# Last block's second layer norm split between GpSimd and VectorE, pair order swapped; more TensorE warm-up products; repair threshold of the chunk-start guess set to 2^-18

A Trainium2 kernel in raw Bass, reviewed for correctness before it was run.

## The reference

~~~python
import numpy as np
import jax
import jax.numpy as jnp
def _softmax(x, axis=-1):
    return jax.nn.softmax(x, axis=axis)
def _gelu(x):
    return jax.nn.gelu(x, approximate=True)
def _silu(x):
    return jax.nn.silu(x)
def _sigmoid(x):
    return jax.nn.sigmoid(x)
def _layernorm(x, axis=-1, eps=1e-05):
    m = jnp.mean(x, axis=axis, keepdims=True)
    v = jnp.var(x, axis=axis, keepdims=True)
    return (x - m) / jnp.sqrt(v + eps)
def _scatter_add(tgt, idx, src, axis=0):
    return tgt.at[idx].add(src)
def _segment_sum(src, seg, n):
    return jax.ops.segment_sum(src, seg, n)
kernel_name = 'mk_seq_postln_d1_jaxref_r4_c9e7ab'
def setup_inputs(seed: int=0):
    np.random.seed(seed)
    _w = jnp.asarray
    def _L0_attn_setup():
        import jax, jax.numpy as jnp
        import numpy as np
        B, T, D_MODEL, D_STATE = (8, 512, 256, 64)
        key = jax.random.key(seed)
        ks = jax.random.split(key, 11)
        def lecun(k, shape):
            fan_in = shape[0]
            return jax.random.normal(k, shape, jnp.float32) / jnp.sqrt(jnp.float32(fan_in))
        return {'x': jax.random.normal(ks[0], (B, T, D_MODEL), jnp.float32), 'W_in': lecun(ks[1], (D_MODEL, D_STATE)), 'b_in': jnp.zeros((D_STATE,), jnp.float32), 'W_gate': lecun(ks[2], (D_MODEL, D_MODEL)), 'b_gate': jnp.zeros((D_MODEL,), jnp.float32), 'A': lecun(ks[3], (D_STATE, D_STATE)), 'Bm': lecun(ks[4], (D_STATE, D_STATE)), 'C': lecun(ks[5], (D_MODEL, D_STATE)), 'D': lecun(ks[6], (D_MODEL, D_STATE)), 'W_out': lecun(ks[7], (D_MODEL, D_MODEL)), 'b_out': jnp.zeros((D_MODEL,), jnp.float32)}
    _L0_attn_in = _L0_attn_setup()
    def _L0_ffn_setup():
        import jax, jax.numpy as jnp
        import numpy as np
        def _binarize(w):
            alpha = jax.lax.stop_gradient(jnp.mean(jnp.abs(w), axis=1, keepdims=True))
            bw = alpha * jnp.sign(w)
            return w + jax.lax.stop_gradient(bw - w)
        key = jax.random.key(seed)
        k1, k2, k3, k4, k5 = jax.random.split(key, 5)
        D, H = (256, 1024)
        x = jax.random.normal(k1, (64, 196, D), dtype=jnp.float32)
        w1 = jax.random.normal(k2, (H, D), dtype=jnp.float32) * 0.02
        b1 = jax.random.normal(k3, (H,), dtype=jnp.float32) * 0.02
        w2 = jax.random.normal(k4, (D, H), dtype=jnp.float32) * 0.02
        b2 = jax.random.normal(k5, (D,), dtype=jnp.float32) * 0.02
        return {'x': x, 'w1': w1, 'b1': b1, 'w2': w2, 'b2': b2}
    _L0_ffn_in = _L0_ffn_setup()
    _d = {'L0_attn_x': _L0_attn_in['x'], 'L0_attn_W_in': _L0_attn_in['W_in'], 'L0_attn_b_in': _L0_attn_in['b_in'], 'L0_attn_W_gate': _L0_attn_in['W_gate'], 'L0_attn_b_gate': _L0_attn_in['b_gate'], 'L0_attn_A': _L0_attn_in['A'], 'L0_attn_Bm': _L0_attn_in['Bm'], 'L0_attn_C': _L0_attn_in['C'], 'L0_attn_D': _L0_attn_in['D'], 'L0_attn_W_out': _L0_attn_in['W_out'], 'L0_attn_b_out': _L0_attn_in['b_out'], 'L0_ffn_w1': _L0_ffn_in['w1'], 'L0_ffn_b1': _L0_ffn_in['b1'], 'L0_ffn_w2': _L0_ffn_in['w2'], 'L0_ffn_b2': _L0_ffn_in['b2']}
    _x0 = _d['L0_attn_x']
    _d['L0_attn_x'] = jax.random.normal(jax.random.fold_in(jax.random.key(seed), 1), (2, 4096, 256), dtype=_x0.dtype)
    del _x0
    return _d
def reference(L0_attn_x, L0_attn_W_in, L0_attn_b_in, L0_attn_W_gate, L0_attn_b_gate, L0_attn_A, L0_attn_Bm, L0_attn_C, L0_attn_D, L0_attn_W_out, L0_attn_b_out, L0_ffn_w1, L0_ffn_b1, L0_ffn_w2, L0_ffn_b2):
    def _L0_attn_ref(x, W_in, b_in, W_gate, b_gate, A, Bm, C, D, W_out, b_out):
        import jax, jax.numpy as jnp
        import numpy as np
        B, T, D_MODEL, D_STATE = (8, 512, 256, 64)
        b, t, d_model = x.shape
        d_state = A.shape[0]
        u = x @ W_in + b_in
        g = jax.nn.sigmoid(x @ W_gate + b_gate)
        u_seq = jnp.swapaxes(u, 0, 1)
        g_seq = jnp.swapaxes(g, 0, 1)
        x_seq = jnp.swapaxes(x, 0, 1)
        def step(h_prev, inputs):
            u_t, g_t, x_t = inputs
            h_t = jnp.tanh(h_prev @ A + u_t @ Bm)
            y_t = h_t @ C.T + u_t @ D.T
            y_t = g_t * y_t + (1.0 - g_t) * x_t
            return (h_t, y_t)
        h0 = jnp.zeros((b, d_state), x.dtype)
        _, ys = jax.lax.scan(step, h0, xs=(u_seq, g_seq, x_seq))
        ys = jnp.swapaxes(ys, 0, 1)
        return ys @ W_out + b_out + x
    def _L0_ffn_ref(x, w1, b1, w2, b2):
        import jax, jax.numpy as jnp
        import numpy as np
        def _binarize(w):
            alpha = jax.lax.stop_gradient(jnp.mean(jnp.abs(w), axis=1, keepdims=True))
            bw = alpha * jnp.sign(w)
            return w + jax.lax.stop_gradient(bw - w)
        bw1 = _binarize(w1)
        h = jnp.einsum('bsd,hd->bsh', x, bw1) + b1
        h = jax.nn.gelu(h, approximate=False)
        bw2 = _binarize(w2)
        out = jnp.einsum('bsh,dh->bsd', h, bw2) + b2
        return out
    x = L0_attn_x
    x = _layernorm(x + _L0_attn_ref(x, L0_attn_W_in, L0_attn_b_in, L0_attn_W_gate, L0_attn_b_gate, L0_attn_A, L0_attn_Bm, L0_attn_C, L0_attn_D, L0_attn_W_out, L0_attn_b_out), axis=-1)
    x = _layernorm(x + _L0_ffn_ref(x, L0_ffn_w1, L0_ffn_b1, L0_ffn_w2, L0_ffn_b2), axis=-1)
    return x
_drawn_inputs = setup_inputs
def setup_inputs(seed=0):
    import zlib
    import numpy as np
    out = dict(_drawn_inputs(seed))
    spreads = {'L0_attn_b_in': (0.0, 0.52), 'L0_attn_b_gate': (0.0, 0.727), 'L0_attn_b_out': (0.0, 0.1)}
    factors = {'L0_ffn_b1': 8.0, 'L0_ffn_b2': 2.923}
    for name, (base, spread) in spreads.items():
        noise = np.random.default_rng([zlib.crc32(name.encode()), seed]).standard_normal(out[name].shape)
        drawn = base * np.exp(spread * noise) if base else spread * noise
        out[name] = jnp.asarray(drawn.astype(out[name].dtype))
    for name, factor in factors.items():
        out[name] = (out[name] * factor).astype(out[name].dtype)
    return out
~~~

## The kernel before

This version passed the check below.

Parts that the change does not touch are left out, as marked.

~~~python
from contextlib import ExitStack
import concourse.bass as bass
from concourse import mybir
F32 = mybir.dt.float32
F16 = mybir.dt.float16
F32R = mybir.dt.float32r
I32 = mybir.dt.int32
ALU = mybir.AluOpType
ACT = mybir.ActivationFunctionType
AX = mybir.AxisListType
P = 128
STEPS = 4
RING = 3
WARM_UP = 6
WARM = 40
LN_EPS = 1e-5
GUESS_TOLERANCE = -1.0
X_SCALE = 1024.0
TOP = 2.0 ** 14
EXPONENT_BITS = 0x7F800000
def gated_rnn_ffn(nc, x, W_in, b_in, W_gate, b_gate, A, Bm, C, D, W_out, b_out, w1, b1, w2, b2, out):
    BATCH, T, DM = x.shape
    NS = A.shape[0]
    H = w1.shape[0]
    KD = DM // P
    HC = H // P
    CHUNKS = P // BATCH
    L = T // CHUNKS
    NB = L // STEPS
    N = STEPS * P
    T0 = L - WARM
    B0 = T0 // STEPS
    LATE = 5
    GATED = NB - LATE
    PREP = 10
    assert NS == 64 and KD == 2 and L % STEPS == 0 and T0 % STEPS == 0 and N == 512 and HC == 8
    assert (NB - 1 - B0) % RING == 0 and GATED == NB - B0 + 1
    x_rows = x.rearrange("b (c s) d -> (b c) s d", s=L)
    out_rows = out.rearrange("b (c s) d -> (b c) s d", s=L)
    with ExitStack() as ctx:
        def sb(name, shape, dt=F32):
            return ctx.enter_context(nc.sbuf_tensor(name, shape, dt))
        def sem(name):
            return ctx.enter_context(nc.semaphore(name))
        xT = sb("xT", [P, NB, KD, N])
        gT = sb("gT", [P, NB, KD, N])
        hu = sb("hu", [P, L + 1, P])
        w_in = sb("w_in", [P, KD, P])
        w_gate = sb("w_gate", [P, KD, DM])
        w_out_hi = sb("w_out_hi", [P, KD, DM], F32R)
# ... lines 51 to 68 left out
        with nc.sbuf_tensor("neg_w1", [P, HC, DM], F16) as neg_w1, nc.sbuf_tensor("x_load", [P, STEPS, DM], F32) as x_load:
# ... lines 70 to 74 left out
        hid = sb("hid", [P, 3, 2, N], F16)
        fin = sb("fin", [P, STEPS, DM])
        stats = sb("stats", [P, 2, STEPS, 6])
        moments = sb("moments", [P, 2, STEPS, 2])
        rstd = sb("rstd", [P, 2, STEPS])
        bank = [ctx.enter_context(nc.psum_tensor(f"bank{i}", [P, N], F32)) for i in range(8)]
# ... lines 81 to 130 left out
        s_xb = sem("x_plus_bias_ready")
        s_ln = sem("norm_chain")
        s_v1 = sem("first_variance_ready")
        s_rs1 = sem("first_rstd_ready")
        s_v2 = sem("second_variance_ready")
        s_rs2 = sem("second_rstd_ready")
        s_x1 = sem("x1_ready")
        s_x1t = sem("x1_transposed")
        s_xhi = sem("x1_hi_ready")
        s_xlo = sem("x1_lo_ready")
        s_x1b = sem("residual_ready")
        s_f1 = sem("hidden_product")
        s_gelu = sem("gelu_ready")
        s_hhi = sem("hidden_hi_ready")
        s_hlo = sem("hidden_lo_ready")
        s_f2 = sem("ffn_product")
        s_fin = sem("ffn_sum_ready")
        s_r2 = sem("ffn_residual_ready")
        s_or = sem("out_ready")
        s_st = sem("out_stored")
        def xrow_buf(slot):
            return gT[:, slot].rearrange("p k n -> p (k n)").rearrange("p (s d) -> p s d", d=DM)
        def rows_of(buf, n):
            return buf[:, n].rearrange("p k n -> p (k n)").rearrange("p (s d) -> p s d", d=DM)
        x1T = xT[:, :, :, :].rearrange("p b k n -> p b (k n)").bitcast(F16).rearrange(
            "p b (h s k r) -> p b h s k r", h=2, s=STEPS, k=KD)
        STAGED = 4
        w1_stage = gT[:, NB - 2:NB].rearrange("p b k n -> p (b k n)").rearrange("p (j d) -> p j d", d=DM)
        w2_stage = gT[:, NB - STAGED:NB - 2].rearrange("p b k n -> p (b k n)").rearrange("p (k h) -> p k h", k=KD)
        w1_sgn = hid[:, 0:2].rearrange("p a b n -> p (a b n)").rearrange("p (j d) -> p j d", d=DM)
        w2_sgn = g32[:, :, :].rearrange("p a n -> p (a n)").bitcast(F16).rearrange("p (k h) -> p k h", k=KD)
        neg_w2 = fin[:, :, :].rearrange("p a b -> p (a b)").bitcast(F16).rearrange("p (k h) -> p k h", k=KD)
        cd_stage = x1_rows[:, 0:1, :].rearrange("p a (k n) -> p (a k) n", k=KD)
        w_out_stage = x1_rows[:, 2:4, :]
        diag = x1_rows[:, 1:2, :].rearrange("p a (k n) -> p (a k) n", k=KD)
        end_state = hu[0:NS, L, :].rearrange("p (b c) -> p b c", b=BATCH)[:, :, 0:CHUNKS - 1]
        guess = hu[0:NS, 0, :].rearrange("p (b c) -> p b c", b=BATCH)[:, :, 1:CHUNKS]
        gap = x1_rows[0:NS, 0, 0:P - BATCH].rearrange("p (b c) -> p b c", b=BATCH)
        ones = x1_rows[:, 2, 0:P]
# ... lines 170 to 178 left out
        def apart(eng):
            eng.wait_ge(s_const, 3)
        block = ctx.enter_context(nc.Block())
        @block.sync
        def _(sp):
            for s in range(STEPS):
                sp.dma_start(xrow_buf(0)[:, s, :], x_rows[:, T0 + s, :]).then_inc(s_x0[s], 16)
            for o in range(1, RING):
                sp.dma_start(xrow_buf(o), x_rows[:, T0 + o * STEPS:T0 + (o + 1) * STEPS, :]).then_inc(s_xin[o], 16)
            with sp.Fori(0, (NB - 1 - B0) // RING - 1) as i:
                for q in range(RING):
                    sp.wait_ge(s_xt, i * (RING * STEPS) + (q + 1) * STEPS)
                    sp.dma_start(xrow_buf(q), x_rows[:, bass.ds(i * (RING * STEPS) + (T0 + (RING + q) * STEPS), STEPS), :]
                                 ).then_inc(s_xin[q], 16)
            for o in range(NB - B0 - 1, NB):
                block_o = (B0 + o) % NB
                sp.wait_ge(s_xt, (o - RING + 1) * STEPS)
                sp.dma_start(xrow_buf(o % RING), x_rows[:, block_o * STEPS:(block_o + 1) * STEPS, :]
                             ).then_inc(s_xin[o % RING], 16)
            sp.dma_start(w1_stage, w1.rearrange("(p j) d -> p j d", j=HC)).then_inc(s_w12, 16)
            sp.dma_start(w2_stage, w2.rearrange("(k p) h -> p k h", p=P)).then_inc(s_w12, 16)
            sp.dma_start(x_load[:, :, :], x_rows[:, 0:STEPS, :]).then_inc(s_xl, 16)
            for n in range(1, 4):
                sp.wait_ge(s_omm, n * 2)
                sp.dma_start(x_load[:, :, :], x_rows[:, n * STEPS:(n + 1) * STEPS, :]).then_inc(s_xl, 16)
            with sp.Fori(0, NB - 4) as i:
                sp.wait_ge(s_or, i + 1)
                sp.dma_start(out_rows[:, bass.ds(i * STEPS, STEPS), :], rows_of(gT, i)).then_inc(s_st, 16)
                sp.wait_ge(s_omm, i * 2 + 8)
                sp.dma_start(x_load[:, :, :], x_rows[:, bass.ds((i + 4) * STEPS, STEPS), :]).then_inc(s_xl, 16)
            for n in range(NB - 4, NB - 1):
                sp.wait_ge(s_or, n + 1)
                sp.dma_start(out_rows[:, n * STEPS:(n + 1) * STEPS, :], rows_of(gT, n)).then_inc(s_st, 16)
            for pair in range(2):
                sp.wait_ge(s_or, NB + pair)
                at = L - STEPS + 2 * pair
                sp.dma_start(out_rows[:, at:at + 2, :], rows_of(gT, NB - 1)[:, 2 * pair:2 * pair + 2, :]).then_inc(s_st, 16)
            sp.wait_ge(s_st, 16 * (NB + 1))
        @block.gpsimd
        def _(pool):
            pool.memset(ident[:, :], 0.0).then_inc(s_ident, 1)
            pool.memset(hu[0:NS, 0, :], 0.0).then_inc(s_h0, 1)
            pool.memset(hu[0:NS, T0, :], 0.0).then_inc(s_h, 1)
            pool.memset(w_in[:, :, 0:NS], 0.0).then_inc(s_h0, 1)
            pool.memset(neg_half[:, :], -0.5).then_inc(s_const, 1)
            pool.wait_ge(s_ident, 1)
            pool.affine_select(out=ident[:, :], in_=ident[:, :], compare_op=ALU.not_equal, fill=1.0, base=0,
                               pattern=[[-1, P]], channel_multiplier=1).then_inc(s_const, 1)
            pool.wait_ge(s_const, 2)
            pool.tensor_copy(ident16[:, :], ident[:, :]).then_inc(s_const, 1)
            pool.dma_start(cd_stage[:, :, 0:NS], C.rearrange("(k p) s -> p k s", p=P)).then_inc(s_wc, 16)
            pool.dma_start(cd_stage[:, :, NS:2 * NS], D.rearrange("(k p) s -> p k s", p=P)).then_inc(s_wc, 16)
            pool.dma_start(w_out_stage, W_out.rearrange("(k p) m -> p k m", p=P)).then_inc(s_wc, 16)
            pool.dma_start(b1_col[:, :], b1.rearrange("(p j) -> p j", j=HC)).then_inc(s_wc, 16)
            pool.dma_start(half_b_out[:, :], b_out.partition_broadcast(P)).then_inc(s_wc, 16)
            pool.dma_start(b2_row[:, :], b2.partition_broadcast(P)).then_inc(s_wc, 16)
            def align(n, steps):
                for step in steps:
                    apart(pool)
                    pool.wait_ge(s_shift, n * STEPS + step)
                    pool.tensor_copy(hu[0:NS, bass.ds(n * STEPS + step, 1), :],
                                     hu[0:NS, bass.ds(n * STEPS + step + 1, 1), :]).then_inc(s_shift, 1)
            def mix(n):
                for m in range(KD):
                    apart(pool)
                    pool.wait_ge(s_t, n * KD + m + 1)
                    pool.tensor_tensor(gT[:, n, m, :], gT[:, n, m, :], xT[:, n, m, :], ALU.subtract).then_inc(s_ys, 1)
            def add_bias(n):
                apart(pool)
                pool.wait_ge(s_xl, n * 16 + 16)
                pool.tensor_tensor(x1_rows[:, :, :], x_load[:, :, :],
                                   half_b_out[:, None, :].broadcast_to([P, STEPS, DM]), ALU.add).then_inc(s_xb, 1)
            def residual(n):
                apart(pool)
                pool.wait_ge(s_x1, n * 2 + 2)
                pool.tensor_tensor(rows_of(gT, n), x1_rows[:, :, :],
                                   b2_row[:, None, :].broadcast_to([P, STEPS, DM]), ALU.add).then_inc(s_x1b, 1)
            def second_sum(n):
                apart(pool)
                pool.wait_ge(s_fin, n * 2 + 2)
                pool.wait_ge(s_x1b, n + 1)
                pool.tensor_tensor(rows_of(gT, n), fin[:, :, :], rows_of(gT, n), ALU.add).then_inc(s_r2, 1)
            def first_rstd(n, pair):
                apart(pool)
# ... lines 263 to 265 left out
            def second_rstd(n):
                apart(pool)
                pool.wait_ge(s_v2, n + 1)
                pool.tensor_tensor(rstd[:, 1, :], rstd[:, 1, :], neg_half[:, :], ALU.pow).then_inc(s_rs2, 1)
            def iteration(n, stage_y, stage_a, final, align_next=True):
                if stage_y:
# ... lines 272 to 274 left out
                if stage_y and align_next:
                    align(n + 3, range(STEPS - 1))
                if stage_a:
                    first_rstd(n + 1, 0)
                if stage_y and align_next:
                    align(n + 3, (STEPS - 1,))
                if stage_a:
                    first_rstd(n + 1, 1)
                    residual(n + 1)
                if final:
                    second_rstd(n - 1)
                if stage_y:
                    apart(pool)
                    pool.wait_ge(s_x1t, n * 2 + 4)
                    pool.wait_ge(s_x1b, n + 2)
                    add_bias(n + 2)
            pool.wait_ge(s_const, 3)
            pool.wait_ge(s_done, 1)
            pool.wait_ge(s_hb, 1)
            add_bias(0)
            mix(0)
            for pair in range(2):
                first_rstd(0, pair)
            mix(1)
            pool.wait_ge(s_x1t, 2)
            pool.wait_ge(s_x1b, 1)
            add_bias(1)
            iteration(0, True, True, False)
            with pool.Fori(1, NB - 3) as i:
                iteration(i, True, True, True)
            iteration(NB - 3, True, True, True, align_next=False)
            iteration(NB - 2, False, True, True)
            iteration(NB - 1, False, False, True)
            for pair in range(2):
                tiles = slice(2 * pair, 2 * pair + 2)
                pool.wait_ge(s_v2, NB + pair)
                pool.tensor_tensor(rstd[:, 1, tiles], rstd[:, 1, tiles], neg_half[:, 0:2], ALU.pow).then_inc(s_rs2, 1)
        @block.scalar
        def _(act):
            act.dma_start(w_in[:, :, NS:P], W_in.rearrange("(k p) s -> p k s", p=P)).then_inc(s_win, 16)
            act.dma_start(b_in_col[NS:P, :], b_in.rearrange("(s a) -> s a", a=1)).then_inc(s_bin, 16)
            act.dma_start(w_rec[0:NS, :], A).then_inc(s_wrec, 16)
            act.dma_start(w_rec[NS:P, :], Bm).then_inc(s_wrec, 16)
            act.dma_start(w_gate[:, :, :], W_gate.rearrange("(k p) m -> p k m", p=P)).then_inc(s_wb, 16)
            act.dma_start(b_gate_col[:, :], b_gate.rearrange("(k p) -> p k", p=P),
                          allow_slow_non_contiguous=True).then_inc(s_wb, 16)
            act.wait_ge(s_const, 3)
            nc.scalar.activation(small[0:1, 28:29], ident[0:1, 0:1], ACT.Sigmoid)
            with act.Fori(B0, NB) as j:
                for s in range(STEPS):
                    act.wait_ge(s_scan, j * STEPS + (s + 1 - T0))
                    nc.scalar.activation(hu[0:NS, bass.ds(j * STEPS + s + 1, 1), :],
                                         bank[6 + s % 2][0:NS, None, 0:P], ACT.Tanh).then_inc(s_h, 1)
            def gate(j, m):
                act.wait_ge(s_gmm, j * KD + m + 1)
                nc.scalar.activation(gT[:, j, m, :], bank[m][:, :], ACT.Sigmoid,
                                     bias=b_gate_col[:, m:m + 1]).then_inc(s_g, 1)
            def sweep1_block(j, second, first):
                for s in range(STEPS):
                    act.wait_ge(s_scan, j * STEPS + (WARM + s + 1))
                    nc.scalar.activation(hu[0:NS, bass.ds(j * STEPS + s + 1, 1), :],
                                         bank[6 + s % 2][0:NS, None, 0:P], ACT.Tanh).then_inc(s_h, 1)
                    if s == 0 and second is not None:
                        gate(second, 1)
                    if s == 2 and first is not None:
                        gate(first, 0)
            act.wait_ge(s_wb, 32)
            with act.Fori(0, B0 - 1) as j:
                sweep1_block(j, None, None)
# ... lines 344 to 353 left out
            with act.If(differ):
                with act.Fori(0, CHUNKS) as r:
                    with act.Fori(0, L // 2) as j:
                        for s in range(2):
                            act.wait_ge(s_rscan, r * L + j * 2 + s + 1)
                            nc.scalar.activation(hu[0:NS, bass.ds(j * 2 + s + 1, 1), :],
                                                 bank[6 + s][0:NS, None, 0:P], ACT.Tanh).then_inc(s_rh, 1)
            def ys_high(n, m, first=False):
                act.wait_ge(s_ys, n * KD + m + 1)
                if m == 0 and not first:
                    act.wait_ge(s_omm, n * 2)
                nc.scalar.activation(ys_hi[:, m, :], gT[:, n, m, :], ACT.Copy).then_inc(s_yhi, 1)
            def x1_hi(n, pair):
                act.wait_ge(s_x1t, n * 2 + pair + 1)
# ... lines 368 to 403 left out
            iteration(NB - 1, False, False)
        @block.tensor
        def _(pe):
            def transpose_step(o, s, slot, wait_bank=True):
                if wait_bank:
                    pe.wait_ge(s_xtr, o * STEPS - STEPS + s + 1)
                for k in range(KD):
                    done = nc.tensor.transpose(bank[s][:, k * P:(k + 1) * P],
                                               xrow_buf(slot)[:, s, k * P:(k + 1) * P], ident[:, :])
                done.then_inc(s_xt, 1)
            def u_part(o, j, half, k, wait_bank=True):
                if k == 0:
                    pe.wait_ge(s_xtr, o * STEPS + 2 * half + 2)
                    if wait_bank:
                        pe.wait_ge(s_u, o * 2 - 2 + half + 1)
                done = nc.tensor.matmul(bank[4 + half][:, 0:N // 2], w_in[:, k, :],
                                        xT[:, j, k, half * (N // 2):(half + 1) * (N // 2)],
                                        start=(k == 0), stop=(k == KD - 1))
                if k == KD - 1:
                    done.then_inc(s_umm, 1)
            def scan_step(t, parity, done_sem):
                nc.tensor.matmul(bank[6 + parity][0:NS, 0:P], w_rec[:, :], hu[:, t, :],
                                 start=True, stop=True).then_inc(done_sem, 1)
            def arrived(o):
                return 16 * (o // RING + (1 if o % RING else 0))
            def feed(s, o, j, slot, slot2, loads2):
                if s == 0:
                    for tile in range(1, STEPS):
                        transpose_step(o, tile, slot)
                if s == 1:
                    u_part(o, j, 0, 0)
                if s == 2:
                    u_part(o, j, 0, 1)
                    u_part(o, j, 1, 0)
                if s == 3:
                    u_part(o, j, 1, 1)
                    if slot2 is not None:
                        pe.wait_ge(s_xin[slot2], loads2)
                        transpose_step(o + 1, 0, slot2)
            pe.wait_ge(s_h0, 1)
            for i in range(WARM_UP):
                nc.tensor.matmul(bank[7][:, 0:P], hu[0:NS, 0, :], hu[0:NS, 0, :], start=True, stop=True)
            pe.wait_ge(s_const, 2)
            for half in range(2):
                for s in (2 * half, 2 * half + 1):
                    pe.wait_ge(s_x0[s], 16)
                    transpose_step(0, s, 0, wait_bank=False)
                if half == 0:
                    pe.wait_ge(s_win, 16)
                    pe.wait_ge(s_h0, 2)
                for k in range(KD):
                    u_part(0, B0, half, k, wait_bank=False)
            pe.wait_ge(s_xin[1], arrived(1))
            transpose_step(1, 0, 1)
            pe.wait_ge(s_wrec, 32)
            def sweep0_block(o, q, nxt, loads2):
                j = o + B0
                for s in range(STEPS):
                    pe.wait_ge(s_u, o * 2 + s // 2 + 1)
                    pe.wait_ge(s_h, o * STEPS + s + 1)
                    scan_step(j * STEPS + s, s % 2, s_scan)
                    feed(s, o + 1, nxt, (q + 1) % RING, (q + 2) % RING, loads2)
            with pe.Fori(0, (NB - 1 - B0) // RING) as i:
                for q in range(RING):
                    sweep0_block(i * RING + q, q, i * RING + (q + 1 + B0), i * 16 + arrived(q + 2))
            sweep0_block(NB - 1 - B0, (NB - 1 - B0) % RING, 0, arrived(NB - 1 - B0 + 2))
            def gate_product(j, m, k, first=False):
                if k == 0 and not first:
                    pe.wait_ge(s_g, j * KD - KD + m + 1)
                done = nc.tensor.matmul(bank[m][:, :], w_gate[:, k, m * P:(m + 1) * P], xT[:, j, k, :],
                                        start=(k == 0), stop=(k == KD - 1))
                if k == KD - 1:
                    done.then_inc(s_gmm, 1)
            def gate_block(j):
                for m in range(KD):
                    for k in range(KD):
                        gate_product(j, m, k)
            pe.wait_ge(s_guess, 1)
            def sweep1_step(j, s):
                pe.wait_ge(s_h, j * STEPS + (1 + WARM + s))
                scan_step(j * STEPS + s, s % 2, s_scan)
# ... lines 485 to 501 left out
            def prepare_signs(s):
                if s == 0:
                    pe.wait_ge(s_sgn, 2)
                    for k in range(KD):
                        for j in range(HC):
                            done = nc.tensor.transpose(bank[2 + k][:, :].bitcast(F16)[:, j * P:(j + 1) * P],
                                                       w1_sgn[:, j, k * P:(k + 1) * P], ident16[:, :])
                        done.then_inc(s_wtp, 1)
                if s == 1:
                    for j in range(HC):
                        for k in range(KD):
                            at = (j % 4) * DM + k * P
                            done = nc.tensor.transpose(bank[4 + j // 4][:, :].bitcast(F16)[:, at:at + P],
                                                       w2_sgn[:, k, :].rearrange("p (q j) -> p q j", j=HC)[:, :, j],
                                                       ident16[:, :])
                        if j % 4 == 3:
                            done.then_inc(s_wtp, 1)
            def prepare_rows(s):
                if s == 0:
                    pe.wait_ge(s_wc, 96)
                    pe.wait_ge(s_wt, 1)
                    for k in range(KD):
                        done = nc.tensor.transpose(bank[2][:, k * P:(k + 1) * P], cd_stage[:, k, :], ident[:, :])
                    done.then_inc(s_cdp, 1)
                    pe.wait_ge(s_dg, 2)
                    pe.wait_ge(s_wt, 2)
                    for k in range(KD):
                        done = nc.tensor.matmul(bank[3][:, k * P:(k + 1) * P], ones, diag[:, k, :], start=True, stop=True)
                    done.then_inc(s_a2p, 1)
                    pe.wait_ge(s_prep, 4)
                    pe.wait_ge(s_wt, 3)
                    nc.tensor.transpose(bank[4][0:1, 0:P], bound_max, ident[:, :]).then_inc(s_mt, 1)
                if s == 2:
                    pe.wait_ge(s_m1, 1)
                    pe.wait_ge(s_wt, 4)
                    nc.tensor.matmul(bank[5][:, 0:1], ones[0:1, :], bound_all, start=True,
                                     stop=True).then_inc(s_mb, 1)
            with pe.Fori(B0, PREP) as j:
# ... lines 540 to 545 left out
            pe.wait_ge(s_cmp, 3)
            nc.tensor.matmul(bank[6][0:1, 0:1], gap_flag, ones[0:NS, 0:1], start=True, stop=True).then_inc(s_cnt, 1)
            gate_block(GATED + 1)
            pe.wait_ge(s_flag, 1)
# ... lines 550 to 597 left out
            def ffn_out(n, c, first=False):
                pe.wait_ge(s_hlo, n * HC + c + 1)
                for tile in range(STEPS):
                    if c == 0 and not first and tile % 2 == 0:
                        pe.wait_ge(s_fin, n * 2 - 1 + tile // 2)
                    for part in range(2):
                        done = nc.tensor.matmul(bank[tile // 2][:, tile % 2 * DM:(tile % 2 + 1) * DM],
# ... lines 605 to 643 left out
        def _(dve):
# ... lines 645 to 648 left out
            def u_out(o, j, half):
                dve.wait_ge(s_umm, o * 2 + half + 1)
                nc.vector.tensor_scalar(
                    hu[NS:P, bass.ds(j * STEPS + half * 2, 2), :],
                    bank[4 + half][NS:P, 0:N // 2].rearrange("p (s r) -> p s r", r=P),
                    b_in_col[NS:P, :], None, ALU.add).then_inc(s_u, 1)
            x_out(0, B0, 0)
            x_out(0, B0, 1)
# ... lines 657 to 677 left out
            nc.vector.tensor_reduce(alpha1[:, :], w1_stage, AX.X, ALU.add, apply_absolute_value=True)
            nc.vector.tensor_reduce(alpha2[:, :], w2_stage, AX.X, ALU.add, apply_absolute_value=True).then_inc(s_prep, 1)
            dve.wait_ge(s_prep, 1)
            nc.vector.scalar_tensor_tensor(out=w1_sgn, in0=w1_stage, scalar=0.0, in1=neg_w1[:, :, :], op0=ALU.is_gt,
# ... lines 682 to 697 left out
            dve.wait_ge(s_prep, 2)
            nc.vector.tensor_tensor(bound, alpha1[:, :], abs_b1, ALU.add).then_inc(s_prep, 1)
            dve.wait_ge(s_prep, 3)
            nc.vector.tensor_reduce(bound_max, bound, AX.X, ALU.max).then_inc(s_prep, 1)
# ... lines 702 to 740 left out
            dve.wait_ge(s_cmp, 2)
            nc.vector.tensor_scalar(gap_flag, gap_max, GUESS_TOLERANCE, None, ALU.is_gt).then_inc(s_cmp, 1)
            dve.wait_ge(s_cnt, 1)
            nc.vector.tensor_copy(flag_i[:, :], bank[6][0:1, 0:1]).then_inc(s_flag, 1)
# ... lines 745 to 754 left out
            def gate_y(n, m):
                dve.wait_ge(s_ymm, n * KD + m + 1)
                nc.vector.tensor_tensor(gT[:, n, m, :], bank[2 + m][:, :], gT[:, n, m, :], ALU.mult).then_inc(s_t, 1)
            def ys_low(n, m):
                dve.wait_ge(s_yhi, n * KD + m + 1)
# ... lines 760 to 762 left out
            PER = 9
            def first_sum(n, pair):
                dve.wait_ge(s_omm, n * 2 + pair + 1)
                dve.wait_ge(s_xb, n + 1)
                for e in range(2):
                    t = 2 * pair + e
                    done = nc.vector.scalar_tensor_tensor(out=x1_rows[:, t, :], in0=x1_rows[:, t, :], scalar=2.0,
                                                          in1=bank[6 + pair][:, e * DM:(e + 1) * DM], op0=ALU.mult,
                                                          op1=ALU.add)
                done.then_inc(s_ln, 1)
            def spread(which, rows, tiles):
                for t in tiles:
                    done = nc.vector.bn_stats(stats[:, which, t, :], rows[:, t, :])
                done.then_inc(s_ln, 1)
            def mean_and_variance(which, tiles):
                for t in tiles:
                    done = nc.vector.bn_aggr(moments[:, which, t, :], stats[:, which, t, :])
                done.then_inc(s_ln, 1)
            def add_eps(which, tiles, done_sem):
                lo, hi = tiles[0], tiles[-1] + 1
                nc.vector.tensor_scalar(rstd[:, which, lo:hi], moments[:, which, lo:hi, 1], LN_EPS, None,
                                        ALU.add).then_inc(done_sem, 1)
            def normalise(which, rows, tiles, done_sem):
                for t in tiles:
                    done = nc.vector.tensor_scalar(rows[:, t, :], rows[:, t, :], moments[:, which, t, 0:1],
                                                   rstd[:, which, t:t + 1], ALU.subtract, ALU.mult)
                done.then_inc(done_sem, 1)
            PAIRS = ((0, 1), (2, 3))
            ALL = (0, 1, 2, 3)
# ... lines 792 to 794 left out
            def second_norm(n):
                dve.wait_ge(s_rs2, n + 1)
                normalise(1, rows_of(gT, n), ALL, s_or)
            def x1_lo(n, pair):
# ... lines 799 to 804 left out
            def hidden_lo(n, c):
                dve.wait_ge(s_hhi, n * HC + c + 1)
                nc.vector.scalar_tensor_tensor(out=hid[:, c % 3, 1, :], in0=g32[:, c % 2, :],
                                               scalar=hid_scale[:, 0:1], in1=hid[:, c % 3, 0, :], op0=ALU.mult,
                                               op1=ALU.subtract).then_inc(s_hlo, 1)
            def pair_sums(pair):
                return nc.vector.tensor_tensor(fin[:, 2 * pair:2 * pair + 2, :],
                                               bank[pair][:, :].rearrange("p (e d) -> p e d", d=DM),
                                               alpha2_row[:, None, :].broadcast_to([P, 2, DM]), ALU.mult)
            def ffn_scale(n):
                dve.wait_ge(s_f2, n * HC + HC)
                for pair in range(2):
                    pair_sums(pair).then_inc(s_fin, 1)
            def iteration(n, stage_y, stage_a, final, store, base, kept=()):
                link = base
# ... lines 820 to 835 left out
                if stage_a:
                    first_sum(n + 1, 0)
                    link += 1
                    dve.wait_ge(s_ln, link)
                    spread(0, x1_rows, PAIRS[0])
                    link += 1
                    spread0 = link
                    first_sum(n + 1, 1)
                    link += 1
                    sum1 = link
                    dve.wait_ge(s_ln, spread0)
                hidden_lo(n, 2)
                if stage_a:
                    mean_and_variance(0, PAIRS[0])
                    link += 1
                    moments0 = link
                    dve.wait_ge(s_ln, sum1)
                    spread(0, x1_rows, PAIRS[1])
                    link += 1
                    spread1 = link
                    dve.wait_ge(s_ln, moments0)
                    add_eps(0, PAIRS[0], s_v1)
                if final:
                    dve.wait_ge(s_r2, n)
                    spread(1, rows2, PAIRS[0])
                    link += 1
                hidden_lo(n, 3)
                if stage_a:
                    dve.wait_ge(s_ln, spread1)
                    first_norm(n + 1, 0)
                    mean_and_variance(0, PAIRS[1])
                    link += 1
                    moments1 = link
                if final:
                    spread(1, rows2, PAIRS[1])
                    link += 1
                    spread2 = link
                if stage_a:
                    dve.wait_ge(s_ln, moments1)
                    add_eps(0, PAIRS[1], s_v1)
                if final:
                    dve.wait_ge(s_ln, spread2)
                hidden_lo(n, 4)
                if stage_a:
                    first_norm(n + 1, 1)
                if final:
                    mean_and_variance(1, ALL)
                    link += 1
                    moments2 = link
                hidden_lo(n, 5)
                if final:
                    dve.wait_ge(s_ln, moments2)
                    add_eps(1, ALL, s_v2)
                hidden_lo(n, 6)
                if stage_a:
# ... lines 891 to 894 left out
            def align(n):
                for step in range(n * STEPS, (n + 1) * STEPS):
                    if step > 0:
                        dve.wait_ge(s_shift, step)
                    nc.vector.tensor_copy(hu[0:NS, step, :], hu[0:NS, step + 1, :]).then_inc(s_shift, 1)
            align(0)
            keep_x(GATED - 1)
# ... lines 902 to 907 left out
            align(2)
            keep_x(GATED + 1)
            link = 0
            for pair in range(2):
                first_sum(0, pair)
                link += 1
                dve.wait_ge(s_ln, link)
                spread(0, x1_rows, PAIRS[pair])
                link += 1
                dve.wait_ge(s_ln, link)
                mean_and_variance(0, PAIRS[pair])
                link += 1
                dve.wait_ge(s_ln, link)
                add_eps(0, PAIRS[pair], s_v1)
            for pair in range(2):
                first_norm(0, pair)
            for m in range(KD):
                gate_y(1, m)
            dve.wait_ge(s_x1, 2)
            nc.vector.tensor_tensor(rows_of(gT, 0), x1_rows[:, :, :], b2_row[:, None, :].broadcast_to([P, STEPS, DM]),
                                    ALU.add).then_inc(s_x1b, 1)
            for pair in range(2):
                x1_lo(0, pair)
            at = iteration(0, True, True, False, False, link, kept=(GATED + 2, GATED + 3))
            at = iteration(1, True, True, True, False, at, kept=(GATED + 4,))
            with dve.Fori(2, NB - 2) as i:
                iteration(i, True, True, True, True, i * PER + (at - 2 * PER))
            at = iteration(NB - 2, False, True, True, True, at + (NB - 4) * PER)
            at = iteration(NB - 1, False, False, True, True, at)
            second_norm(NB - 2)
            link = at
            last = rows_of(gT, NB - 1)
            dve.wait_ge(s_f2, NB * HC)
            for pair, tiles in enumerate(PAIRS):
                pair_sums(pair).then_inc(s_ln, 1)
                link += 1
                dve.wait_ge(s_ln, link)
                for t in tiles:
                    done = nc.vector.tensor_tensor(last[:, t, :], fin[:, t, :], last[:, t, :], ALU.add)
                done.then_inc(s_ln, 1)
                link += 1
                dve.wait_ge(s_ln, link)
                spread(1, last, tiles)
                link += 1
                dve.wait_ge(s_ln, link)
                mean_and_variance(1, tiles)
                link += 1
                dve.wait_ge(s_ln, link)
                add_eps(1, tiles, s_v2)
            for pair, tiles in enumerate(PAIRS):
                dve.wait_ge(s_rs2, NB + pair)
                normalise(1, last, tiles, s_or)
_INS = ['L0_attn_x', 'L0_attn_W_in', 'L0_attn_b_in', 'L0_attn_W_gate', 'L0_attn_b_gate', 'L0_attn_A', 'L0_attn_Bm',
        'L0_attn_C', 'L0_attn_D', 'L0_attn_W_out', 'L0_attn_b_out', 'L0_ffn_w1', 'L0_ffn_b1', 'L0_ffn_w2', 'L0_ffn_b2']
def kernel(**inputs):
    import numpy as _np
    import concourse.bacc as _bacc
    from concourse import mybir as _mybir
    from concourse.bass_utils import run_bass_kernel_spmd as _run
    nc = _bacc.Bacc("TRN2", target_bir_lowering=False, num_devices=1)
    arrays, args = {}, []
    for name in _INS:
        a = _np.ascontiguousarray(inputs[name])
        arrays[f"in_{name}"] = a
        args.append(nc.dram_tensor(f"in_{name}", a.shape, _mybir.dt.from_np(a.dtype), kind="ExternalInput").ap())
    shape = arrays["in_L0_attn_x"].shape
    args.append(nc.dram_tensor("out_rows", shape, _mybir.dt.float32, kind="ExternalOutput").ap())
    gated_rnn_ffn(nc, *args)
    r = _run(nc, [arrays], core_ids=[0])
    return r.results[0]["out_rows"]
~~~

## The change

The final block's tail is shortened. GpSimd adds the residual for the first two row tiles while VectorE adds and normalises the last two. The second pair is therefore finished, scaled and stored first. At the start, small zero products follow each input transpose so that TensorE stays active while it waits for loads. The repair sweep over the chunks now runs only when the guessed chunk start states differ from the computed end states by more than 2^-18.

~~~diff
--- before.py
+++ after.py
@@ -10,12 +10,11 @@
 AX = mybir.AxisListType
 P = 128
 STEPS = 4
 RING = 3
-WARM_UP = 6
 WARM = 40
 LN_EPS = 1e-5
-GUESS_TOLERANCE = -1.0
+GUESS_TOLERANCE = 2.0 ** -18
 X_SCALE = 1024.0
 TOP = 2.0 ** 14
 EXPONENT_BITS = 0x7F800000
 def gated_rnn_ffn(nc, x, W_in, b_in, W_gate, b_gate, A, Bm, C, D, W_out, b_out, w1, b1, w2, b2, out):
@@ -208,10 +207,10 @@
                 sp.dma_start(x_load[:, :, :], x_rows[:, bass.ds((i + 4) * STEPS, STEPS), :]).then_inc(s_xl, 16)
             for n in range(NB - 4, NB - 1):
                 sp.wait_ge(s_or, n + 1)
                 sp.dma_start(out_rows[:, n * STEPS:(n + 1) * STEPS, :], rows_of(gT, n)).then_inc(s_st, 16)
-            for pair in range(2):
-                sp.wait_ge(s_or, NB + pair)
+            for done, pair in enumerate((1, 0)):
+                sp.wait_ge(s_or, NB + done)
                 at = L - STEPS + 2 * pair
                 sp.dma_start(out_rows[:, at:at + 2, :], rows_of(gT, NB - 1)[:, 2 * pair:2 * pair + 2, :]).then_inc(s_st, 16)
             sp.wait_ge(s_st, 16 * (NB + 1))
         @block.gpsimd
@@ -304,11 +303,15 @@
                 iteration(i, True, True, True)
             iteration(NB - 3, True, True, True, align_next=False)
             iteration(NB - 2, False, True, True)
             iteration(NB - 1, False, False, True)
-            for pair in range(2):
+            pool.wait_ge(s_fin, NB * 2 - 1)
+            pool.wait_ge(s_x1b, NB)
+            last = rows_of(gT, NB - 1)
+            pool.tensor_tensor(last[:, 0:2, :], fin[:, 0:2, :], last[:, 0:2, :], ALU.add).then_inc(s_r2, 1)
+            for done, pair in enumerate((1, 0)):
                 tiles = slice(2 * pair, 2 * pair + 2)
-                pool.wait_ge(s_v2, NB + pair)
+                pool.wait_ge(s_v2, NB + done)
                 pool.tensor_tensor(rstd[:, 1, tiles], rstd[:, 1, tiles], neg_half[:, 0:2], ALU.pow).then_inc(s_rs2, 1)
         @block.scalar
         def _(act):
             act.dma_start(w_in[:, :, NS:P], W_in.rearrange("(k p) s -> p k s", p=P)).then_inc(s_win, 16)
@@ -439,16 +442,20 @@
                     u_part(o, j, 1, 1)
                     if slot2 is not None:
                         pe.wait_ge(s_xin[slot2], loads2)
                         transpose_step(o + 1, 0, slot2)
+            def keep_warm(products):
+                for i in range(products):
+                    nc.tensor.matmul(bank[7][:, 0:P], hu[0:NS, 0, :], hu[0:NS, 0, :], start=True, stop=True)
             pe.wait_ge(s_h0, 1)
-            for i in range(WARM_UP):
-                nc.tensor.matmul(bank[7][:, 0:P], hu[0:NS, 0, :], hu[0:NS, 0, :], start=True, stop=True)
+            keep_warm(6)
             pe.wait_ge(s_const, 2)
             for half in range(2):
                 for s in (2 * half, 2 * half + 1):
                     pe.wait_ge(s_x0[s], 16)
                     transpose_step(0, s, 0, wait_bank=False)
+                    keep_warm(1)
+                keep_warm(1)
                 if half == 0:
                     pe.wait_ge(s_win, 16)
                     pe.wait_ge(s_h0, 2)
                 for k in range(KD):
@@ -937,27 +944,27 @@
             second_norm(NB - 2)
             link = at
             last = rows_of(gT, NB - 1)
             dve.wait_ge(s_f2, NB * HC)
-            for pair, tiles in enumerate(PAIRS):
-                pair_sums(pair).then_inc(s_ln, 1)
-                link += 1
-                dve.wait_ge(s_ln, link)
-                for t in tiles:
-                    done = nc.vector.tensor_tensor(last[:, t, :], fin[:, t, :], last[:, t, :], ALU.add)
-                done.then_inc(s_ln, 1)
-                link += 1
-                dve.wait_ge(s_ln, link)
-                spread(1, last, tiles)
-                link += 1
-                dve.wait_ge(s_ln, link)
-                mean_and_variance(1, tiles)
-                link += 1
-                dve.wait_ge(s_ln, link)
-                add_eps(1, tiles, s_v2)
-            for pair, tiles in enumerate(PAIRS):
-                dve.wait_ge(s_rs2, NB + pair)
-                normalise(1, last, tiles, s_or)
+            for pair in range(2):
+                pair_sums(pair).then_inc(s_fin, 1)
+            dve.wait_ge(s_fin, NB * 2)
+            nc.vector.tensor_tensor(last[:, 2:4, :], fin[:, 2:4, :], last[:, 2:4, :], ALU.add).then_inc(s_ln, 1)
+            dve.wait_ge(s_ln, link + 1)
+            spread(1, last, PAIRS[1])
+            dve.wait_ge(s_r2, NB)
+            spread(1, last, PAIRS[0])
+            dve.wait_ge(s_ln, link + 2)
+            mean_and_variance(1, PAIRS[1])
+            dve.wait_ge(s_ln, link + 3)
+            mean_and_variance(1, PAIRS[0])
+            dve.wait_ge(s_ln, link + 4)
+            add_eps(1, PAIRS[1], s_v2)
+            dve.wait_ge(s_ln, link + 5)
+            add_eps(1, PAIRS[0], s_v2)
+            for done, pair in enumerate((1, 0)):
+                dve.wait_ge(s_rs2, NB + done)
+                normalise(1, last, PAIRS[pair], s_or)
 _INS = ['L0_attn_x', 'L0_attn_W_in', 'L0_attn_b_in', 'L0_attn_W_gate', 'L0_attn_b_gate', 'L0_attn_A', 'L0_attn_Bm',
         'L0_attn_C', 'L0_attn_D', 'L0_attn_W_out', 'L0_attn_b_out', 'L0_ffn_w1', 'L0_ffn_b1', 'L0_ffn_w2', 'L0_ffn_b2']
 def kernel(**inputs):
     import numpy as _np
~~~

## The check

The check is the build for the chip, then a run in the instruction-level simulator with its race detector on. The run must end, and the outputs must be finite and agree with the reference within bounds. The ways it can end:

A. it passes
B. a data race: two accesses to the same memory (SBUF, PSUM or DRAM) that nothing orders, a PSUM bank conflict among them
C. a semaphore race: a wait that different increments can meet, or an increment or clear that is not ordered with a wait and can change what the wait sees
D. deadlock or hang: instructions wait on each other for ever, whether the build finds the cycle, the simulator stops, or the run times out
E. NaN or inf turns up in an output or on the way
F. wrong values: finite, but they differ from the reference by more than the check allows
G. a read of memory that was never written or still holds another tile's data, or an access out of bounds
H. the build refuses the kernel: no space, an operand or instruction that the hardware rules do not allow, or a check of the builder such as low-precision accumulation
I. the chip stops the program with an error

## The review, before the run

The shapes give BATCH=2, CHUNKS=64, L=64, NB=16, B0=6. The excerpt hides some helper bodies, so some counts are inferred from the visible waits.

**Semaphore counts in the tail**
- `s_fin`: `ffn_scale` is taken to run for blocks 0..14, giving 30. This agrees with `pe.wait_ge(s_fin, n * 2 - 1 + tile // 2)`, whose largest value is 30. The two new `pair_sums(pair).then_inc(s_fin, 1)` give 31 and 32. GpSimd waits for `NB * 2 - 1` = 31, exactly pair 0. VectorE waits for 32. Only VectorE increments it, in order.
- `s_r2`: 15 from `second_sum`, and 16 from the new GpSimd add. `dve.wait_ge(s_r2, NB)` needs that add.
- `s_x1b`: one from VectorE for block 0 and 15 from `residual(1..15)`. The wait for `NB` needs every increment, so no other mix can meet it.
- `s_ln` from `link`: add +1, spread of pair 1 +2, spread of pair 0 +3, aggregates +4 and +5. Each consumer waits for its own producer's number.
- `s_v2` and `s_rs2`: 15 before the tail, then 16 for pair 1 and 17 for pair 0. `enumerate((1, 0))` with `NB + done` has the same order on VectorE and GpSimd.
- `s_or`: 16 means pair 1 and 17 means pair 0, and the store loop uses that order with `at` from `pair`. Stores total 17, matching `16 * (NB + 1)`.

**Deadlock.** GpSimd reaches its new add after `second_rstd(NB - 2)`, whose `s_v2` value 15 comes from VectorE's last iteration. VectorE's `second_norm(NB - 2)` needs `s_rs2` 15, which that instruction gives. VectorE then makes the `pair_sums` without waiting on the new add. There is no cycle.

**Buffers in the tail**
- `fin[:, 0:2]` is overwritten only after `second_sum(14)` has read it, through `dve.wait_ge(s_r2, n)` with n=15. GpSimd reads tiles 0:2 while VectorE writes and reads tiles 2:4, which are disjoint.
- `last`: GpSimd updates 0:2 and VectorE updates 2:4. GpSimd's read of its own residual is ordered by `s_x1b`. VectorE's read of 2:4 follows `residual(15)` through the later GpSimd increments it already waited on, as in the passing version.
- `stats`, `moments`, `rstd`: VectorE's `s_fin` wait of 32 puts `second_norm(14)` behind it before they are rewritten. GpSimd's `pow` on tiles 2:4 may overlap `add_eps` on 0:2, which are separate bytes.
- The pair 1 store reads tiles 2:4 while pair 0 is normalised in tiles 0:2.

**TensorE warm-up.** `keep_warm` reads `hu[0:NS, 0, :]`, zeroed before `s_h0` reaches 1, and writes only `bank[7]`. All calls precede `sweep0_block`. ScalarE reads banks 6 and 7 only after `s_scan`, so there is no reader and no bank conflict. `bank[4 + half]` accumulation groups are not interrupted. Products are finite zeros. The guess is written to row 0 only after the first sweep, which TensorE's program order and `s_scan` put behind these reads.

**Threshold.** With -1.0 any non-negative gap set the flag, so the repair always ran; now it normally should not. Pre-activations have standard deviation near 1.3, so tanh with a unit-scale `A` contracts by about 0.6 per step. Over 40 steps that is about 1e-9, and float32 noise is near 1e-7, both under 3.8e-6. If the threshold is exceeded, the earlier path runs. A start error below 3.8e-6 decays and is harmless.

**Build.** Operands match the earlier kinds: three-dimensional slices of `rows_of`, float32 in SBUF, start partition 0. The visible code has no remaining use of `WARM_UP`.

Least trust goes to the skipped repair branch. Its surroundings are partly hidden, and an ordering that existed only through the repair would now be gone. The visible chain does not depend on it: `s_rscan` and `s_rh` appear only for the repair, TensorE continues after `s_flag`, and GpSimd waits for `s_done`.

Chances: A 88%, B 4%, C 2%, D 2%, E 0.5%, F 2%, G 0.5%, H 0.5%, I 0.5%.

Forecast: A.

## The result

The version passed the check.

## Which parts matter

Each of these was run through the same check:

- the change without its part at lines 308 to 310 (from `for pair in range(2):`) of the kernel before: deadlocked ("DeadlockException: Deadlock detected! / simulate(): machine quiescent with 19 timeline(s) still parked — deadlock: /   core 0 I-164: parked on SemWait { wait: SyncWait { sync_type: semaphore, id: 173, ant_name: Some("out_ready"), wait_mode: sem_ge_imm, wait_value: Some(16), wait_reg: None }, receive_overhead_ns: 0 }")
- the change without its part at lines 941 to 959 (from `for pair, tiles in enumerate(PAIRS):`) of the kernel before: deadlocked ("DeadlockException: Deadlock detected! / simulate(): machine quiescent with 9 timeline(s) still parked — deadlock: /   core 0 I-164: parked on SemWait { wait: SyncWait { sync_type: semaphore, id: 173, ant_name: Some("out_ready"), wait_mode: sem_ge_imm, wait_value: Some(16), wait_reg: None }, receive_overhead_ns: 0 }")

## Why

**The residual add for tiles 0:2, now on GpSimd.** With NB = 16, the visible waits fit 30 increments of `s_fin` before the tail. Two of them are `pe.wait_ge(s_fin, n * 2 - 1 + tile // 2)`, at most 30, and `pool.wait_ge(s_fin, n * 2 + 2)`, 30 for block 14. The tail's `pair_sums(pair).then_inc(s_fin, 1)` gives 31 and 32 in VectorE order, so `pool.wait_ge(s_fin, NB * 2 - 1)` names pair 0 exactly.

The GpSimd add raises `s_r2` from 15 to 16, and `dve.wait_ge(s_r2, NB)` holds `spread(1, last, PAIRS[0])` until then.

Two runs decide that these halves need each other. The printed messages name one parked instruction, waiting on `out_ready` for 16, which in the visible code is Sync's wait; the other places follow from the code.

- Without the GpSimd part, VectorE comes first to `dve.wait_ge(s_r2, NB)`. Its `add_eps` and `normalise` calls stand after that wait. GpSimd's old loop has no add, so no instruction gives the sixteenth `s_r2`. GpSimd then waits for `s_v2` at 16 from VectorE's later `add_eps`, and Sync waits for `s_or`.
- Without the VectorE part, the old code sends its `pair_sums` to `s_ln`, so `s_fin` stays at 30. GpSimd parks at its wait for 31, which stands before its `pow` loop. VectorE passes both `add_eps` calls and waits for `s_rs2` at 16, which only that loop would give. Sync waits behind VectorE.

**The swapped pair order.** `add_eps(1, PAIRS[1], s_v2)` is issued first, so 16 on `s_v2` means tiles 2:4. GpSimd, the final `normalise` calls and the stores all use `enumerate((1, 0))`. A store loop left in the order 0, 1 would read tiles 0:2 at `s_or` 16 while VectorE may still be normalising them (not run). In the first run above GpSimd's order was also old, but it parked before the order could matter.

**The `s_ln` chain.** The new increments are add, spread of pair 1, spread of pair 0, aggregate of pair 1 and aggregate of pair 0: `link + 1` to `link + 5`. Every consumer waits for its own producer's number. Waiting one too low would leave a read-after-write on VectorE without its semaphore (not run).

**Reuse of `fin` and `last`.** `second_sum(14)` reads all of `fin`. VectorE waits for it at `dve.wait_ge(s_r2, n)` with n = 15, before the tail overwrites `fin`. While GpSimd reads `fin[:, 0:2]`, VectorE writes `fin[:, 2:4]`, which is disjoint.

`residual(15)` precedes `second_rstd(14)` in GpSimd's order, and `second_norm(NB - 2)` waits for that one's `s_rs2` of 15. VectorE's add to tiles 2:4 therefore follows the residual. GpSimd's own add waits for it with `pool.wait_ge(s_x1b, NB)`.

**The extra products.** They read `hu[0:NS, 0, :]`, which is zeroed before `s_h0` reaches 1, and write `bank[7]`. All of them stand before the first `scan_step` in TensorE's program. The first `scan_step` with parity 1 overwrites, with `start=True`, the partitions `0:NS` of `bank[7]` that ScalarE's tanh reads. Sending the extra products to `bank[4]` could have overwritten the first half's `u_part` product before VectorE's `u_out` had read it (not run).

**The threshold.** At -1.0 a non-negative gap always sets the flag; at 2^-18 only a gap above about 3.8e-6 does. The pass shows the outputs stay within bounds for the inputs checked. It does not show whether the repair ran, how large the gap was or how near the bound the error came. The warm-up products, the threshold and the store order were not run separately.

## On a chip

The Trainium skill's page "TensorE: Matmul & The Clock Gate" ties the array's rate to recent activity in a free-running window, so whether the added products save time needs a measurement on a chip. Its page on ScalarE's activation LUTs says results come from table fits and are not fp32-exact; no chip run is shown, so the gap compared with 2^-18 on hardware, and with it the branch taken there, is not shown either.

## The review in hindsight

The forecast was right. The deciding step was counting each tail semaphore against its wait: `s_fin` 31 and 32, `s_r2` 16, and the pair order of `s_v2`, `s_rs2` and `s_or`. The two runs with a part left out fit that count, since each removes the only source of an increment that another engine waits for and stops with Sync short of `s_or` 16.

One step was thinner than the rest. For VectorE's read of `last[:, 2:4, :]` the review relied on "the later GpSimd increments it already waited on, as in the passing version" without naming one. One visible line is `dve.wait_ge(s_rs2, n + 1)` in `second_norm`, reached with n = NB - 2, which follows `residual(15)` in GpSimd's order.

The contraction estimate behind the threshold is plausible, but no run measured the gap. The review rightly put the least trust in that branch.

## What to carry to other kernels

When work moves from one engine to another, count the final value of every semaphore on both sides. Here, leaving out either half of the move left a wait one increment short, and the run deadlocked. When the order of pieces is swapped, check that every engine in the chain assigns the same count to the same piece, including the stores. A parked wait named in a deadlock message may be only the last link, so follow the chain back to a missing increment or a cycle of waits.
